# A change to a kernel

A Trainium2 kernel in raw Bass. Each change is traced through the code before it is run; then its result is given, and at the end why.

## The inputs

The reference program's inputs, by name, type and shape:

~~~text
L0_attn_x: float32 [1, 2048, 512]
L0_attn_W_qkv: float32 [512, 1536]
L0_attn_b_qkv: float32 [1536]
L0_attn_W_out: float32 [512, 512]
L0_attn_b_out: float32 [512]
L0_ffn_W1: float32 [2048, 512]
L0_ffn_W2: float32 [512, 2048]
L0_ffn_W3: float32 [2048, 512]
L0_c: float32 [1, 512]
L0_wmod: float32 [512, 3072]
L1_attn_Wq: float32 [512, 512]
L1_attn_bq: float32 [512]
L1_attn_Wk: float32 [512, 512]
L1_attn_bk: float32 [512]
L1_attn_Wv: float32 [512, 512]
L1_attn_bv: float32 [512]
L1_attn_Wo: float32 [512, 512]
L1_attn_bo: float32 [512]
L1_ffn_gate_w: float32 [1408, 512]
L1_ffn_up_w: float32 [1408, 512]
L1_ffn_down_w: float32 [512, 1408]
L1_ffn_gate_s: float32 [1408]
L1_ffn_up_s: float32 [1408]
L1_ffn_down_s: float32 [512]
L1_c: float32 [1, 512]
L1_wmod: float32 [512, 3072]
~~~

## The kernel

This version passes the check below. Parts that the changes do not touch are left out, as marked.

~~~python
from contextlib import ExitStack
import concourse.bass as bass
from concourse import mybir
F32 = mybir.dt.float32
F32R = mybir.dt.float32r
BF16 = mybir.dt.bfloat16
ALU = mybir.AluOpType
ACT = mybir.ActivationFunctionType
AX_X = mybir.AxisListType.X
P = 128
S = 2048
D = 512
# ... lines 13 to 15 left out
KT = D // P
T = S // P
NB = S // 512
# ... lines 19 to 26 left out
def build_program(nc, a, out):
    with ExitStack() as whole:
# ... lines 29 to 31 left out
        def sem(ctx, name):
            def give_back():
                nc.clear_and_free_semaphores(held.pop(id(ctx)))
                nc.all_engine_barrier()
            if id(ctx) not in held:
                held[id(ctx)] = []
                if ctx is not whole:
                    ctx.callback(give_back)
            held[id(ctx)].append(nc.alloc_semaphore(name))
            return held[id(ctx)][-1]
        def dram(name, shape, dt=F32):
            return nc.dram_tensor(name, shape, dt).ap()
        stored = sem(whole, "output_stored")
        banks = whole.enter_context(nc.psum_tensor("banks", [P, 8, 512], F32))
        bank = [banks[:, i, :] for i in range(8)]
        ident = sb(whole, "ident", [P, P])
        hadamard = sb(whole, "hadamard", [P, P], F32R)
        mod_cols = sb(whole, "mod_cols", [P, 2, 6, KT])
        tokens_a = sb(whole, "tokens_a", [P, T, D])
        early = sb(whole, "early_weights", [P, KT * D])
        early_loaded = sem(whole, "early_loaded")
# ... lines 53 to 59 stand in the diff
        w2_mixed = dram("w2_mixed", [H0, D])
        gates = dram("gates", [2 * 2, D])
        max_dram = dram("max_dram", [2, 2 * 4 * TB, P])
        def tile_rows(ap):
            return ap.rearrange("(t p) d -> p t d", p=P)
        def load_early_projection(sp, w, layer):
            sp.dma_start(early_square, tile_rows(w)).then_inc(early_loaded, 16)
            sp.dma_start(early_gate[:], gates[2 * layer:2 * layer + 1, :].broadcast_to([P, D])).then_inc(early_loaded, 16)
        def load_early_pair(sp, gate_w, up_w):
            for m, w in enumerate((gate_w, up_w)):
                sp.dma_start(early_pair[:, m, :, :], tile_rows(w)[:, :, 0:2 * P]).then_inc(early_loaded, 16)
        class Norm:
            def __init__(self, ctx, tag, src, shift, scale, ht_hi, ht_lo, used=None, zbufs=2, alloc=None, z=None, places=(0,) * NB, casts=False, z_of=None, h_of=None, ht_of=None):
                alloc = alloc or (lambda *what: sb(ctx, *what))
                self.used = used
                self.places, self.casts = places, casts
                self.src, self.shift, self.scale, self.ht = src, shift, scale, (ht_hi, ht_lo)
                self.stats = alloc(tag + "stats", [P, TB, 6])
                self.mv = alloc(tag + "mv", [P, 2, TB, 2])
                self.ve = alloc(tag + "ve", [P, 2, TB])
                self.std = alloc(tag + "std", [P, 2, TB])
# ... lines 81 to 86 left out
                self.ht_of = ht_of or (lambda b: [half[:, :, self.cols(b)] for half in self.ht])
# ... lines 88 to 99 left out
            def half_stats_vector(self, dve, b, half):
                for t in (2 * half, 2 * half + 1):
                    nc.vector.bn_stats(self.stats[:, t, :], self.src(b, t)).then_inc(self.stats_done, 1)
            def stats_vector(self, dve, b, halves=(0, 1)):
                q, base = b % 2, 10 * b
                for half in halves:
                    self.half_stats_vector(dve, b, half)
# ... lines 107 to 116 left out
            def z_vector(self, dve, b):
# ... lines 118 to 123 left out
                for t in range(TB):
                    nc.vector.tensor_scalar(self.z_of(b)[:, t, :], self.src(b, t), self.mv[:, q, t, 0:1],
                                            self.rstd[:, q, t:t + 1], ALU.subtract,
                                            ALU.mult).then_inc(self.z_ready, 1)
# ... lines 128 to 156 left out
            def split_vector(self, dve, b):
                for k in range(KT):
# ... lines 159 to 163 left out
                    nc.vector.tensor_tensor(self.ht_of(b)[1][:, k, :], self.h_of(b)[:, i % 2, :],
                                            self.ht_of(b)[0][:, k, :], ALU.subtract).then_inc(self.ht_ready, 1)
# ... lines 166 to 177 left out
            return mm
        def project_out(ctx, alloc, tag, next_w, bias, src, src_ready, res_ready, there, raw=early_square):
            gate = early_gate[:]
            w_hi = alloc(tag + "w_hi", [P, KT, D], F32R)
            w_lo = alloc(tag + "w_lo", [P, KT, D], F32R)
            c_hi = alloc(tag + "c_hi", [P, 2, G, 2 * P], F32R)
            c_lo = alloc(tag + "c_lo", [P, 2, G, 2 * P], F32R)
            bias_row = alloc(tag + "bias", [P, D])
            bias_loaded = sem(ctx, tag + "bias_loaded")
            gated = sem(ctx, tag + "w_gated_s")
            bias_gated = sem(ctx, tag + "bias_gated")
            w_hi_s = sem(ctx, tag + "w_hi_s")
            merged = sem(ctx, tag + "merged")
            w_ready = sem(ctx, tag + "w_ready")
            hi_s = sem(ctx, tag + "c_hi_s")
            c_ready = sem(ctx, tag + "c_ready")
            xb_ready = sem(ctx, tag + "xb_ready")
            proj = sem(ctx, tag + "proj")
            x_ready = sem(ctx, tag + "x_ready")
            class Parts:
# ... lines 198 to 203 stand in the diff
                    sp.wait_ge(w_ready, KT)
                    load_early_pair(sp, *next_w)
                def weights_scalar(act):
                    for k in range(KT):
                        act.wait_ge(gated, k + 1)
                        nc.scalar.copy(w_hi[:, k, :], raw[:, k, :]).then_inc(w_hi_s, 1)
                def bias_vector(dve):
                    dve.wait_ge(bias_loaded, 16)
                    nc.vector.tensor_tensor(bias_row[:], bias_row[:], gate, ALU.mult).then_inc(bias_gated, 1)
                def merged_tensor(pe, k, left):
                    nc.tensor.matmul(bank[2 + k][:], left, raw[:, k, :], start=True, stop=True).then_inc(merged, 1)
                def merged_scalar(act):
                    for k in range(KT):
                        act.wait_ge(merged, k + 1)
                        nc.scalar.copy(w_hi[:, k, :], bank[2 + k][:]).then_inc(w_hi_s, 1)
                def merged_vector(dve, ks):
                    for k in ks:
                        dve.wait_ge(w_hi_s, k + 1)
                        nc.vector.tensor_tensor(w_lo[:, k, :], bank[2 + k][:], w_hi[:, k, :], ALU.subtract).then_inc(w_ready, 1)
                def weights_vector(dve):
                    def lo(k):
                        dve.wait_ge(w_hi_s, k + 1)
                        nc.vector.tensor_tensor(w_lo[:, k, :], raw[:, k, :], w_hi[:, k, :], ALU.subtract).then_inc(w_ready, 1)
                    dve.wait_ge(early_loaded, there)
                    for k in range(KT):
                        nc.vector.tensor_tensor(raw[:, k, :], raw[:, k, :], gate, ALU.mult).then_inc(gated, 1)
                        if k:
                            lo(k - 1)
                    lo(KT - 1)
                    dve.wait_ge(bias_loaded, 16)
                    nc.vector.tensor_tensor(bias_row[:], bias_row[:], gate, ALU.mult).then_inc(bias_gated, 1)
                def bias_gpsimd(pool):
                    pool.wait_ge(bias_gated, 1)
# ... lines 237 to 257 stand in the diff
                    src_ready(act, i // 2)
                    if i >= 2:
                        act.wait_ge(proj, 2 * (i - 1))
                    nc.scalar.copy(c_hi[:, i % 2, :, :], Parts.half(i)).then_inc(hi_s, 1)
                def lo_vector(dve, i):
                    dve.wait_ge(hi_s, i + 1)
                    nc.vector.tensor_tensor(c_lo[:, i % 2, :, :], Parts.half(i), c_hi[:, i % 2, :, :],
                                            ALU.subtract).then_inc(c_ready, 1)
                def tensor(pe, i):
                    pe.wait_ge(c_ready, i + 1)
                    for t in range(2):
                        n = 2 * i + t
                        if n >= 4:
                            pe.wait_ge(x_ready, n - 3)
                        c = slice(P * t, P * t + P)
                        for g in range(G):
                            if n == 0:
                                pe.wait_ge(w_ready, g + 1)
                            mm = product(bank[2 + n % 4][:], lambda _: (c_hi[:, i % 2, g, c], c_lo[:, i % 2, g, c]),
                                         lambda _: (w_hi[:, g, :], w_lo[:, g, :]), 1, first=(g == 0), last=(g == G - 1))
                        mm.then_inc(proj, 1)
# ... lines 279 to 283 left out
            return Parts
        def nothing(engine, b, part):
            pass
        def projection_and_norm(out_p, norm, ffn, more_tensor=nothing, more_vector=nothing, prepared=1, behind=None):
            def tensor(pe):
                for b in range(NB):
                    for part in range(2):
                        if b + 1 < NB:
                            more_tensor(pe, b + 1, part)
                        out_p.tensor(pe, 2 * b + part)
# ... lines 294 to 296 left out
            def scalar(act):
                if prepared > 1:
                    act.wait_ge(out_p.parts_ready, prepared)
                for b in range(NB):
                    if 2 * b + 1 >= prepared:
                        out_p.hi_scalar(act, 2 * b + 1)
                    if b:
                        norm.std_scalar(act, b - 1)
                    if b + 1 < NB:
                        out_p.hi_scalar(act, 2 * b + 2)
# ... lines 307 to 313 left out
            def statistics(dve, b):
                dve.wait_ge(out_p.ready, TB * (b + 1))
                norm.stats_vector(dve, b)
                norm.z_vector(dve, b)
            def vector(dve):
                for b in range(NB):
                    if 2 * b + 1 >= prepared:
                        out_p.lo_vector(dve, 2 * b + 1)
                    if b:
                        out_p.add_vector(dve, 2 * b - 1)
# ... lines 324 to 329 left out
                    out_p.add_vector(dve, 2 * b)
                    if b + 1 < NB:
                        out_p.lo_vector(dve, 2 * b + 2)
                        if b:
                            norm.split_vector(dve, b - 1)
                dve.wait_ge(out_p.ready, TB * NB - 2)
                norm.half_stats_vector(dve, NB - 1, 0)
                out_p.add_vector(dve, 2 * NB - 1)
                dve.wait_ge(out_p.ready, TB * NB)
                norm.stats_vector(dve, NB - 1, halves=(1,))
# ... lines 340 to 343 left out
        def feed_forward(ctx, alloc, first, tag, layer, there, gate_w, up_w, down_w, hidden, out_p, norm, used=None,
# ... lines 345 to 360 left out
            gate = tokens_b[:, 6656:6656 + D]
# ... lines 362 to 366 left out
            pieces = [half[:, :].rearrange("p (m k d) -> p m k d", m=4, k=KT) for half in (first, second)]
# ... lines 368 to 400 left out
            class Stage:
                upped, hidden_made, downed, added = up_mm, hid_s, down_mm, x_added
                units, blocks = ubase[-1], len(steps)
                def sync(sp):
                    sp.wait_ge(out_p.parts_ready, 2 * NB)
                    sp.dma_start(gate, gates[2 * layer + 1:2 * layer + 2, :].broadcast_to([P, D])).then_inc(gate_loaded, 16)
                    for s, seg in enumerate(segs):
# ... lines 408 to 414 left out
                        if s == 1 and next_w is not None:
                            sp.wait_ge(gu_ready, gu_before(1))
                            sp.dma_start(early_square, tile_rows(next_w)).then_inc(early_loaded, 16)
                        if s == 0 and not mixed:
                            sp.dma_start(gs[:], gate_s).then_inc(scales_loaded, 16)
                            sp.dma_start(us[:], up_s).then_inc(scales_loaded, 16)
                            sp.dma_start(drow, down_s.broadcast_to([P, D])).then_inc(scales_loaded, 16)
# ... lines 422 to 435 left out
                def tensor(pe, last_norm, behind):
# ... lines 437 to 446 left out
                    def up(k):
# ... lines 448 to 451 left out
                        for c in range(len(segs[s])):
# ... lines 453 to 455 left out
                            elif u == 1:
                                pe.wait_ge(out_p.ready, T - 2)
# ... lines 458 to 500 left out
                def first_weights_scalar(act):
                    act.wait_ge(early_loaded, there)
# ... lines 503 to 506 left out
                def first_weights_gpsimd(pool):
                    for piece, (m, ks) in enumerate(gu_pieces(0)):
                        pool.wait_ge(gu_hi, piece + 1)
                        nc.gpsimd.tensor_tensor(wl[m][0][:, ks, :], raws(0)[m][:, ks, :], wh[m][0][:, ks, :],
                                                ALU.subtract).then_inc(gu_ready, 1)
                def first_down_scalar(act):
                    act.wait_ge(out_p.multiplied, T)
# ... lines 514 to 564 left out
                def vector(dve, last_split, behind):
                    def down_halves(s):
                        if mixed:
                            dve.wait_ge(b_hi_s, s + 1)
                            nc.vector.tensor_tensor(dl[:, s % 2, :, :], raw_d, dh[:, s % 2, :, :], ALU.subtract).then_inc(b_ready, 1)
                        else:
                            dve.wait_ge(d_loaded, 16 * (s + 1))
                    def weights(s):
                        w = len(segs[s]) * P
                        for piece, (m, ks) in enumerate(gu_pieces(s)):
                            dve.wait_ge(gu_hi, gu_before(s) + piece + 1)
                            nc.vector.tensor_tensor(wl[m][s % 2][:, ks, 0:w], raws(s)[m][:, ks, 0:w],
                                                    wh[m][s % 2][:, ks, 0:w], ALU.subtract).then_inc(gu_ready, 1)
                        down_halves(s)
                    def down_weights(s, c):
# ... lines 580 to 585 left out
                        nc.vector.tensor_tensor(down[:, c, :], src, drow, ALU.mult).then_inc(down_s_, 1)
# ... lines 587 to 589 left out
                        nc.vector.tensor_tensor(dl[:, s % 2, c, :], down[:, c, :], dh[:, s % 2, c, :],
                                                ALU.subtract).then_inc(d_ready, 1)
                    def hidden_lo(k, c):
                        u = ubase[k] + c
                        dve.wait_ge(hh_s, u + 1)
                        nc.vector.tensor_tensor(hl[:, k % 2, c, :], act_[:, u % 2, :], hh[:, k % 2, c, :],
                                                ALU.subtract).then_inc(hl_s, 1)
# ... lines 597 to 607 left out
                    if mixed:
                        nc.vector.tensor_scalar(drow, gate, float(H0) ** -0.5, None, ALU.mult).then_inc(drow_ready, 1)
                    else:
                        dve.wait_ge(scales_loaded, 48)
                        nc.vector.tensor_tensor(drow, drow, gate, ALU.mult).then_inc(drow_ready, 1)
                    dve.wait_ge(drow_ready, 1)
                    late = None
                    for k, (s, b) in enumerate(steps):
# ... lines 616 to 622 left out
                        for c, ch in enumerate(segs[s]):
# ... lines 624 to 629 left out
                            if mixed:
                                nc.vector.tensor_tensor(act_[:, u % 2, :], up_bank, silu[:, u % 2, :],
                                                        ALU.mult).then_inc(hid_s, 1)
                            else:
                                nc.vector.scalar_tensor_tensor(out=act_[:, u % 2, :], in0=up_bank,
                                                               scalar=us[:, ch:ch + 1], in1=silu[:, u % 2, :],
                                                               op0=ALU.mult, op1=ALU.mult).then_inc(hid_s, 1)
# ... lines 637 to 657 left out
        def linear_projections(ctx, alloc, kv, k_sum, before):
            qt = tokens_b[:, :].rearrange("p (g t) -> p g t", g=G)
            ht = [[alloc(f"ht5_{part}{q}", [P, KT, 512], F32R) for part in ("hi", "lo")] for q in range(2)]
            w_hi = alloc("w5_hi", [P, 3, KT, D], F32R)
            w_lo = alloc("w5_lo", [P, 3, KT, D], F32R)
# ... lines 663 to 679 left out
            w_ready = sem(ctx, "w5_ready")
# ... lines 681 to 698 left out
            def load_decay(sp, b):
                sp.dma_start(decay_row[:], a["decay_row"][:, 512 * b:512 * b + 512].broadcast_to([P, 512])).then_inc(decay_loaded[b], 16)
            class Stage:
# ... lines 702 to 710 left out
                def first_scalar(act):
                    norm.h_scalar(act, 0)
                    act.wait_ge(early_loaded, QUERY1)
                    act.wait_ge(before.upped, before.units)
                    for k in range(KT):
                        nc.scalar.copy(w_hi[:, 0, k, :], w_raw[0][:, k, :]).then_inc(w_hi_ready, 1)
                def first_vector(dve):
                    norm.split_vector(dve, 0)
                def sync(sp):
                    sp.wait_ge(before.downed, TB * (before.blocks - NB))
                    sp.dma_start(bq[:], a["bq"]).then_inc(small_loaded, 16)
                    sp.dma_start(bk[:], a["bk"].broadcast_to([P, D])).then_inc(small_loaded, 16)
                    sp.dma_start(bv[:], a["bv"].broadcast_to([P, D])).then_inc(small_loaded, 16)
# ... lines 724 to 730 left out
                    sp.wait_ge(w_ready, KT)
# ... lines 732 to 735 left out
                def gpsimd(pool):
                    for k in range(KT):
                        pool.wait_ge(w_hi_ready, k + 1)
                        nc.gpsimd.tensor_tensor(w_lo[:, 0, k, :], w_raw[0][:, k, :], w_hi[:, 0, k, :],
                                                ALU.subtract).then_inc(w_ready, 1)
                    pool.wait_ge(early_loaded, OUT1)
                    for k in range(KT):
                        nc.gpsimd.tensor_tensor(early_square[:, k, :], early_square[:, k, :], early_gate[:], ALU.mult)
                def tensor(pe):
# ... lines 745 to 753 left out
                    def item(b, m):
# ... lines 755 to 761 left out
                        def chunk_ready(k):
                            pe.wait_ge(norm.ht_ready, KT * b + k + 1)
                            if b == 0:
                                pe.wait_ge(w_ready, k + 1)
                        dst = bank[2 + n % 4][:]
                        if m < G:
                            c = slice(P * m, P * m + P)
                            mm = product(dst, lambda k: (w_hi[:, 0, k, c], w_lo[:, 0, k, c]),
                                         lambda k: (norm.ht_of(b)[0][:, k, :], norm.ht_of(b)[1][:, k, :]), KT,
                                         before=chunk_ready if m == 0 else None)
                        else:
                            i = 1 + (m - G) % 2
                            if b == 0 and m < G + 2:
                                pe.wait_ge(w_ready, KT + i)
                            at = P * ((m - G) // 2)
                            c = slice(at, at + P)
                            mm = product(dst, lambda k: (norm.ht_of(b)[0][:, k, c], norm.ht_of(b)[1][:, k, c]),
                                         lambda k: (w_hi[:, i, k, :], w_lo[:, i, k, :]), KT)
# ... lines 780 to 786 left out
                def scalar(act):
# ... lines 788 to 802 left out
                    for i in (1, 2):
                        act.wait_ge(w_loaded[i], 16)
                        nc.scalar.copy(w_hi[:, i, :, :], w_raw[i]).then_inc(w_hi_ready, 1)
# ... lines 806 to 809 left out
                def vector(dve):
                    def weights(i):
                        dve.wait_ge(w_hi_ready, KT + i)
                        dve.wait_ge(w_ready, KT + i - 1)
                        nc.vector.tensor_tensor(w_lo[:, i, :, :], w_raw[i], w_hi[:, i, :, :],
                                                ALU.subtract).then_inc(w_ready, 1)
                    def item(b, m):
                        n = PER * b + m
                        if m < G:
# ... lines 819 to 821 left out
                            if b == 0 and m == 0:
                                dve.wait_ge(w_ready, KT + 2)
                            dve.wait_ge(q_relued, e + 1)
                            nc.vector.tensor_tensor(qt[:, m, 512 * b:512 * b + 512], q_relu[:, e % 2, :],
                                                    decay_row[:], ALU.mult).then_inc(read5, 1)
# ... lines 827 to 850 left out
                    for g in range(G):
                        src = bank[6 + g // 2][:, (g % 2) * kv_cols:(g % 2 + 1) * kv_cols]
                        nc.vector.tensor_tensor(kv[:, g, :], src[:, 0:P], bd_mask[:], ALU.mult)
                        nc.vector.tensor_scalar(k_sum[:, g, :], head_mask[:, g, :], src[:, P:P + 1], None, ALU.mult)
            return Stage
        kv_cols = P + 2
        with ExitStack() as ctx:
# ... lines 858 to 872 left out
            w_hi = sb(mem, "qkv_w_hi", [P, 3, KT, D], F32R)
            w_lo = sb(mem, "qkv_w_lo", [P, 3, KT, D], F32R)
# ... lines 875 to 905 left out
            w_ready = sem(ctx, "w_ready")
# ... lines 907 to 925 left out
            KB = 1024
# ... lines 927 to 934 left out
            qst = [place(f"qst{i}", [P, 4, 512], F32R, at * KB) for i, at in enumerate((0, 24, 40, 64))]
            kst = [place(f"kst{i}", [P, 4, 512], F32R, at * KB) for i, at in enumerate((8, 16, 32, 48, 56, 72, 80))]
            probs = place("probs", [P, PS, 4, 512], F32, 88 * KB)
            pairs_own = place("pairs_own", [P, 4, 512], F32, 120 * KB)
            pairs = [early_square, pairs_own]
            ones = place("ones", [P, HD], F32, 128 * KB)
            turned_rec = place("turned_rec", [P, TB * 4], F32, 128 * KB + 4 * HD)
# ... lines 942 to 944 left out
            NQ = G * NB
# ... lines 946 to 955 left out
            score_mm = sem(ctx, "score_mm")
# ... lines 957 to 965 left out
            def quads_before(n):
                g, j = divmod(n, NB)
                return g * (2 * NB * (NB + 1)) + 2 * j * (j + 1)
# ... lines 969 to 972 left out
            for n in range(NQ):
# ... lines 974 to 977 left out
            slots.append((NQ - 1, tiles_of(NQ - 1)))
            slot_at = {slot: at for at, slot in enumerate(slots)}
            turn_at = [slot_at[(n, tiles_of(n))] for n in range(NQ)]
# ... lines 981 to 985 left out
            QUADS = quads_before(NQ)
            def schedule():
                done, per_quad = PRELUDE, []
                goals = [(quads_before(n) - LEAD, turn_at[n] + 1) for n in range(1, NQ)]
                for q in range(QUADS):
                    free = max(n for n in range(NQ) if n < QS or quads_before(n - QS + 1) + AFTER_LOAD <= q)
                    limit = slot_at[(free + 1, 0)] if free + 1 < NQ else len(slots)
# ... lines 993 to 1004 left out
            quad_of_turn = [next((q for q in range(QUADS) if turn_at[n] in max_of_quad[q]), -1) for n in range(NQ)]
            steps = [(n, i) for n in range(NQ) for i in range(2 * (n % NB + 1))]
# ... lines 1007 to 1049 left out
            def max_vector(dve, slot):
# ... lines 1051 to 1053 left out
                if i == tiles_of(n):
# ... lines 1055 to 1059 left out
                    nc.vector.tensor_tensor(max_rows[:, 1, :], turned_max, max_rows[:, 0, :].bitcast(F32),
                                            ALU.subtract).then_inc(max_read, 1)
# ... lines 1062 to 1077 left out
            def qkv_sync(sp):
# ... lines 1079 to 1098 left out
                sp.dma_start(bias_v[:], a["v_bias"].broadcast_to([P, D])).then_inc(bias_loaded, 16)
# ... lines 1100 to 1106 left out
            def qkv_gpsimd(pool):
# ... lines 1108 to 1121 left out
                pool.dma_start(gates.rearrange("(one r) d -> one r d", one=1),
# ... lines 1123 to 1126 left out
            def qkv_tensor(pe):
# ... lines 1128 to 1155 left out
                def item(b, m):
# ... lines 1157 to 1162 left out
                    if b == 0 and m % G == 0 and m:
                        pe.wait_ge(w_ready, KT + m // G)
                    def chunk_ready(k):
                        pe.wait_ge(norm.ht_ready, KT * b + k + 1)
                        if b == 0:
                            pe.wait_ge(w_ready, k + 1)
# ... lines 1169 to 1171 left out
                    if m < 2 * G:
                        i, c = m // G, slice(P * (m % G), P * (m % G) + P)
                        mm = product(dst, lambda k: (w_hi[:, i, k, c], w_lo[:, i, k, c]),
                                     lambda k: (ht_hi[:, k, cols], ht_lo[:, k, cols]), KT,
                                     before=chunk_ready if m == 0 else None, behind=maxima)
                    else:
                        at = cols.start + P * (m - 2 * G)
                        c = slice(at, at + P)
                        mm = product(dst, lambda k: (ht_hi[:, k, c], ht_lo[:, k, c]),
                                     lambda k: (w_hi[:, 2, k, :], w_lo[:, 2, k, :]), KT, behind=maxima)
# ... lines 1182 to 1189 left out
            def qkv_scalar(act):
# ... lines 1191 to 1210 left out
                def weights(i):
                    if i == 0:
                        for k in range(KT):
                            act.wait_ge(w_chunk_loaded[k], 16)
                            nc.scalar.copy(w_hi[:, 0, k, :], w_raw[0][:, k, :]).then_inc(w_hi_ready, 1)
                        return
                    act.wait_ge(w_loaded[i], 16)
                    nc.scalar.copy(w_hi[:, i, :, :], w_raw[i]).then_inc(w_hi_ready, 1)
# ... lines 1219 to 1231 left out
            def qkv_vector(dve):
# ... lines 1233 to 1236 left out
                def take_sum(i):
# ... lines 1238 to 1248 left out
                    nc.vector.tensor_scalar(gate_sign, bank[7][:], 0.0, 2.0, ALU.is_ge, ALU.mult).then_inc(gate_step, 1)
                    nc.vector.tensor_scalar(gate_size[:], bank[7][:], -1.0, 0.25, ALU.mult, ALU.max).then_inc(gate_step, 1)
# ... lines 1251 to 1253 left out
                    nc.vector.scalar_tensor_tensor(out=gate_rows[:, l, int(vec == GB), :], in0=gate_sign,
                                                   scalar=-1.0, in1=gate_size[:], op0=ALU.add,
                                                   op1=ALU.mult).then_inc(gate_step, 1)
                    dve.wait_ge(gate_step, done + 4)
                    dve.sem_inc(mod_read, 1)
                def item(b, m):
# ... lines 1260 to 1263 left out
                    if m < 2 * G:
# ... lines 1265 to 1270 left out
                        nc.vector.scalar_tensor_tensor(out=out_lo[:, e % 2, :], in0=src,
                                                       scalar=bias_cols[:, m:m + 1], in1=out_hi[:, e % 2, :],
                                                       op0=ALU.add, op1=ALU.subtract).then_inc(qkv_out, 1)
# ... lines 1274 to 1284 left out
                def weights(i):
                    if i == 0:
                        for k in range(KT):
                            dve.wait_ge(w_hi_ready, k + 1)
                            nc.vector.tensor_tensor(w_lo[:, 0, k, :], w_raw[0][:, k, :], w_hi[:, 0, k, :],
                                                    ALU.subtract).then_inc(w_ready, 1)
                        return
                    dve.wait_ge(w_hi_ready, KT + i)
                    nc.vector.tensor_tensor(w_lo[:, i, :, :], w_raw[i], w_hi[:, i, :, :],
                                            ALU.subtract).then_inc(w_ready, 1)
                dve.wait_ge(csilu_ready, 1)
                nc.vector.tensor_copy(cwide[:], csilu[:].unsqueeze(3).broadcast_to([P, 2, KT, 32])).then_inc(cwide_ready, 1)
# ... lines 1297 to 1314 left out
            def attend_sync(sp):
                def load(n):
                    g, j = divmod(n, NB)
                    cols = slice(512 * j, 512 * j + 512)
                    if n >= QS:
                        sp.wait_ge(score_mm, 4 * quads_before(n - QS + 1))
# ... lines 1321 to 1331 left out
                    for part, (qs, ks) in enumerate(((q_hi, k_hi), (q_hi, k_lo), (q_lo, k_hi))):
                        rows = slice(HD * part, HD * part + HD)
                        sp.dma_start(qst[n % QS][rows, :, :].bitcast(F32),
                                     qs[g, :, cols].rearrange("(h d) t -> d h t", h=4)).then_inc(q_loaded[n % QS], 16)
                        sp.dma_start(kst[n % KS][rows, :, :].bitcast(F32),
                                     ks[g, :, cols].rearrange("(h d) t -> d h t", h=4)).then_inc(k_loaded[n % KS], 16)
                def rows_of_max(n):
                    sp.wait_ge(rows_ready, n + 1)
                    if n >= QS:
                        sp.wait_ge(score_mm, 4 * quads_before(n - QS + 1))
                    sp.dma_start(max_dram[n % 2].rearrange("(part ht) q -> ht part q", part=2),
                                 max_rows[:].bitcast(F32)).then_inc(rows_stored, 16)
                    sp.wait_ge(rows_stored, 16 * (n + 1))
                    sp.dma_start(qst[n % QS][BIASROW:BIASROW + 2, :, :].bitcast(F32),
                                 max_dram[n % 2].rearrange("(part h t) q -> part h (t q)", part=2, h=4)
                                 ).then_inc(max_stored[n % QS], 16)
                for n in range(3):
                    load(n)
                rows_of_max(0)
                load(3)
# ... lines 1352 to 1361 stand in the diff
                sp.dma_start(early_gate[:], gates[0:1, :].broadcast_to([P, D])).then_inc(early_loaded, 16)
                for b in range(NB):
                    rows = slice(TB * b, TB * b + TB)
# ... lines 1365 to 1372 stand in the diff
                SLICES = D // FW
                def load_columns(c):
                    pool.dma_start(fw[c % 2], w2[:, :, FW * c:FW * c + FW]).then_inc(fw_loaded, 16)
                def butterfly(step):
                    c, r, odd = step // 8, step % 8 // 2, step % 2
                    if step % 8 == 0:
                        pool.wait_ge(fw_loaded, 16 * (c + 1))
                        if c:
                            pool.wait_ge(fw_stored, 16 * c)
                    elif odd == 0:
                        pool.wait_ge(fw_step, step)
                    half = 1 << r
                    src = fw[(c + r) % 2].rearrange("p (a b h) d -> p a b (h d)", b=2, h=half)
                    dst = fw[(c + r + 1) % 2].rearrange("p (a b h) d -> p a b (h d)", b=2, h=half)
                    nc.gpsimd.tensor_tensor(dst[:, :, odd, :], src[:, :, 0, :], src[:, :, 1, :],
                                            ALU.subtract if odd else ALU.add).then_inc(fw_step, 1)
                    if step % 8 == 7:
                        pool.wait_ge(fw_step, step + 1)
                        pool.dma_start(w2m[:, :, FW * c:FW * c + FW], fw[c % 2]).then_inc(fw_stored, 16)
                        if c + 1 < SLICES:
                            load_columns(c + 1)
                def add_pair(s):
                    o, c0 = pair_index[s], pair_column(s)
                    if o >= 2:
                        pool.wait_ge(pairs_used, o - 1)
                    for h in range(4):
                        pool.wait_ge(exp_done, 4 * (2 * s + 1) + h + 1)
                        nc.gpsimd.tensor_tensor(pairs[o % 2][:, h, c0:512], probs[:, 2 * s % PS, h, c0:512],
                                                probs[:, (2 * s + 1) % PS, h, c0:512], ALU.add).then_inc(pair_ready, 1)
                pool.wait_ge(qkv_done, PER * NB)
                pool.wait_ge(qkv_out, PER * NB)
                nc.gpsimd.memset(ones[:], 1.0).then_inc(ones_ready, 1)
                for i in range(2, KS):
                    pool.wait_ge(ones_ready, i + 1)
                    nc.gpsimd.memset(kst[i][BIASROW:BIASROW + 2, :, :].bitcast(F32), 1.0).then_inc(ones_ready, 1)
                pool.wait_ge(ones_ready, KS + 1)
                mixed_at = {n: c for c, n in enumerate((0, 1, 2, 4, 5, 6, 8, 9))}
                load_columns(0)
                for s, (n, i) in enumerate(steps):
                    if s in pair_index:
                        add_pair(s)
# ... lines 1414 to 1419 stand in the diff
                    return P * max(kt - TB * (n % NB), 0)
                def score(s, half, h):
                    n, i = steps[s]
                    g, j = divmod(n, NB)
                    kt = 2 * i + half
                    sh = 4 * (2 * s + half) + h
                    if i == half == h == 0:
                        pe.wait_ge(max_stored[n % QS], 16 * (n // QS + 1))
                        pe.wait_ge(ones_ready, n + 1 if n < 2 else KS + 1)
                    t = kt - TB * j
                    c0 = min(first_column(n, kt), 2 * P)
                    dst = score_bank(sh)
                    if WIDE_FROM + 3 <= sh < WIDE_FROM + 6:
                        pe.wait_ge(max_read, len(slots))
                    elif sh >= WIDE_FROM + 6:
                        pe.wait_ge(exp_done, sh - 5)
                    elif sh >= 3:
                        pe.wait_ge(exp_done, sh - 2)
                    else:
                        pe.wait_ge(qkv_out, PER * NB - 2 + sh)
# ... lines 1440 to 1446 left out
                    mm.then_inc(score_mm, 1)
                def phase(s, half):
                    tiles = max_of_quad[2 * s + half]
                    for h in range(4):
                        score(s, half, h)
# ... lines 1452 to 1461 left out
                def context(s):
# ... lines 1463 to 1472 left out
                    for half in range(2):
                        q, kt = 2 * s + half, 2 * i + half
                        c0 = first_column(n, kt)
                        pe.wait_ge(exp_done, 4 * q + 4)
                        for h in range(4):
                            at = HD * (4 * g + h)
                            mm = nc.tensor.matmul(bank[6][HD * h:HD * h + HD, c0:512], v[:, kt, at:at + HD],
                                                  probs[:, q % PS, h, c0:512], start=(kt == 0),
                                                  stop=(last and half == 1))
                        if paired:
                            if diagonal and half == 0:
# ... lines 1484 to 1489 left out
                    for half in range(2):
                        q, kt = 2 * s + half, 2 * i + half
# ... lines 1492 to 1511 left out
            def attend_scalar(act):
                for s, (n, i) in enumerate(steps):
                    for half in range(2):
                        q = 2 * s + half
                        c0 = P * max(2 * i + half - TB * (n % NB), 0)
                        for h in range(4):
                            sh = 4 * q + h
                            act.wait_ge(score_mm, sh + 1)
# ... lines 1520 to 1525 left out
            def attend_vector(dve):
                def final_tile(n):
                    return pairs_own[:, 0, :] if n == NQ - 1 else early_gate[:]
                def finalize(n, part):
                    g, j = divmod(n, NB)
                    tile = final_tile(n)
                    if part == 0:
                        dve.wait_ge(probs_read, quads_before(n + 1))
                        dve.wait_ge(pairs_used, pair_index[steps.index((n, 2 * j + 1))] + 1)
                        nc.vector.transpose(tile, bank[7][:]).then_inc(fin_step, 1)
                    elif part == 1:
                        dve.wait_ge(fin_step, 3 * n + 1)
                        nc.vector.reciprocal(turned_rec[:], tile.rearrange("p (b a) -> p b a", a=32)[:, :, 0]).then_inc(fin_step, 1)
                    elif part == 2:
                        dve.wait_ge(fin_step, 3 * n + 2)
                        nc.vector.transpose(tile, turned_rec[:].unsqueeze(2).broadcast_to([P, 4 * TB, 32])).then_inc(fin_step, 1)
                    else:
                        dve.wait_ge(fin_step, 3 * n + 3)
                        if n == 3 * NB:
                            dve.wait_ge(fw_stored, 16 * (D // FW))
                        nc.vector.tensor_tensor(ctx0[:, g, 512 * j:512 * j + 512], bank[6][:], tile,
                                                ALU.mult).then_inc(ctx_done, 1)
                for s, (n, i) in enumerate(steps):
                    for slot in max_of_quad[2 * s]:
                        max_vector(dve, slot)
                    tiles = max_of_quad[2 * s + 1]
                    for part in range(4):
                        if n and i == 0:
# ... lines 1554 to 1570 stand in the diff
                                ctx0, lambda engine, b: engine.wait_ge(ctx_done, NQ - NB + 1 + b),
                                lambda pool, t: pool.wait_ge(res_loaded[t // TB], 16), OUT0, raw0)
            norm2 = Norm(ctx, "n2_", lambda b, t: x[:, TB * b + t, :], mod_cols[:, 0, SB, :],
                         mod_cols[:, 0, CB, :], h2_hi, h2_lo, zbufs=1, alloc=alloc, places=(0, 0, 6, 4), casts=True)
            forward = feed_forward(ctx, alloc, alloc("f0_w_first", [P, 4 * KT * 2 * P], F32R), "f0_", 0, FFN0,
                                   a["w1t"], a["w3t"], w2_mixed, H0, out_p, norm2, next_w=a["w_qkv1"][0])
            both.close()
            layer1 = ExitStack()
            kv = sb(layer1, "kv", [P, G, P])
            k_sum = sb(layer1, "k_sum", [P, G, 32])
            third_map = {"ht5_hi0": 8, "ht5_lo0": 16, "ht5_hi1": 32, "ht5_lo1": 40, "w5_hi": 64, "w5_lo": 88, "w5_raw1": 112,
                         "n3_z": 112, "w5_raw2": 120, "bk": 48, "bv": 50, "decay_row": 56, "bd_mask": 58, "head_mask": 58.5,
                         "decay_col": 59, "bq": 59.25, "q_relu": 0, "k_biased": 4, "v_tile": 24, "k_tile": 52, "n3_h": 60,
                         "n3_stats": 128.5, "n3_mv": 128.625, "n3_ve": 128.75, "n3_std": 128.875, "n3_rstd": 129}
            linear = linear_projections(ctx, lambda name, shape, dt=F32: place(name, shape, dt, int(third_map[name] * KB)),
                                        kv, k_sum, forward)
            on_tensor, on_scalar, on_vector = projection_and_norm(out_p, norm2, forward, prepared=2, behind=linear)
            with nc.Block() as block:
                @block.sync
                def _(sp):
                    qkv_sync(sp)
# ... lines 1592 to 1594 left out
                def _(pool):
                    qkv_gpsimd(pool)
                    attend_gpsimd(pool)
                    out_p.bias_gpsimd(pool)
# ... lines 1599 to 1618 left out
        with layer1 as ffn:
# ... lines 1620 to 1623 left out
            with ExitStack() as ctx:
# ... lines 1625 to 1635 left out
                with ExitStack() as mem:
                    def alloc(name, shape, dt=F32):
                        return sb(mem, name, shape, dt)
                    out_p = project_out(ctx, alloc, "o1_", (a["gate_wt"], a["up_wt"]), a["b_out1"],
                                        at, lambda act, b: act.wait_ge(at_ready, G * (b + 1)),
                                        lambda pool, t: None, OUT1)
# ... lines 1642 to 1644 left out
                forward = feed_forward(ctx, lambda *what: sb(ffn, *what), first_w, "f1_", 1, FFN1, a["gate_wt"], a["up_wt"], a["down_wt"], H1,
                                       out_p, norm, lambda act: act.wait_ge(zb_mm, G * NB),
# ... lines 1647 to 1659 left out
                def attend(dve, i):
# ... lines 1661 to 1663 left out
                    nc.vector.tensor_tensor(here, zb_bank(i), here, ALU.mult).then_inc(at_ready, 1)
# ... lines 1665 to 1669 left out
                on_tensor, on_scalar, on_vector = projection_and_norm(out_p, norm, forward,
                                                                      in_two_parts(zb_step), in_two_parts(attend))
                with nc.Block() as block:
                    @block.sync
                    def _(sp):
                        out_p.sync(sp)
                        sp.dma_start(pattern, a["spread"][:, 0:G * P]).then_inc(spread_loaded, 16)
                        sp.dma_start(of_block[:], a["spread"][:, G * P:G * P + NB]).then_inc(spread_loaded, 16)
                        out_p.next_sync(sp)
                        forward.sync(sp)
                    @block.gpsimd
                    def _(pool):
                        pool.wait_ge(spread_loaded, 32)
                        for b in range(NB):
                            nc.gpsimd.tensor_scalar(spread[:, b, :], pattern, of_block[:, b:b + 1], None,
                                                    ALU.mult).then_inc(spread_ready, 1)
                        out_p.bias_gpsimd(pool)
                        forward.first_weights_gpsimd(pool)
                    @block.tensor
                    def _(pe):
# ... lines 1690 to 1698 left out
                        for g in range(G):
                            if g == 0:
                                pe.wait_ge(kv_copied, 1)
                            out_p.merged_tensor(pe, g, kv_t[:, P * g:P * g + P])
# ... lines 1703 to 1706 left out
                    def _(act):
                        act.wait_ge(kv_turned, 1)
                        nc.scalar.copy(kv_t, bank[6][:]).then_inc(kv_copied, 1)
                        out_p.merged_scalar(act)
                        out_p.hi_scalar(act, 0)
                        on_scalar(act)
                    @block.vector
                    def _(dve):
                        out_p.bias_vector(dve)
# ... lines 1716 to 1722 left out
                        nc.vector.tensor_tensor(z_lo[:], z_sum, z_hi[:], ALU.subtract).then_inc(z_step, 1)
                        out_p.merged_vector(dve, range(0, 1))
                        for i in range(G):
                            attend(dve, i)
                        out_p.merged_vector(dve, range(1, KT))
                        out_p.lo_vector(dve, 0)
# ... lines 1729 to 1751 left out
def kernel(**inputs):
# ... lines 1753 to 1759 left out
    row = lambda m: np.asarray(m).reshape(1, -1)
    arrays = {
# ... lines 1762 to 1764 left out
        "v_bias": row(b[:, 2]),
        "w_out0": inputs["L0_attn_W_out"], "b_out0": row(inputs["L0_attn_b_out"]),
# ... lines 1767 to 1770 left out
        "bq": flat(inputs["L1_attn_bq"]), "bk": row(inputs["L1_attn_bk"]), "bv": row(inputs["L1_attn_bv"]),
        "w_out1": np.asarray(inputs["L1_attn_Wo"]).T, "b_out1": row(inputs["L1_attn_bo"]),
# ... lines 1773 to 1775 left out
        "down_s": row(inputs["L1_ffn_down_s"]),
# ... lines 1777 to 1788 left out
~~~

## The check

Each version is built for the chip and then run in the instruction-level simulator with its race detector on. The run must end, and the outputs must be finite and agree with the reference within bounds. A version can fail by a data race, a semaphore race, a deadlock, NaN or inf, wrong values, a read of memory that it has not written, or a refusal by the build. The simulator fills memory that was never written with NaN and refuses most reads of bytes that still belong to an earlier tile.

## Change 1, to the kernel above

~~~diff
--- before.py
+++ after.py
@@ -53,7 +53,7 @@
         early_square = early[:].rearrange("p (k d) -> p k d", k=KT)
         early_pair = early[:].rearrange("p (m k d) -> p m k d", m=2, k=KT)
         early_gate = sb(whole, "early_gate", [P, D])
-        OUT0, FFN0, QUERY1, OUT1, FFN1 = 32, 64, 80, 112, 144
+        OUT0, FFN0, QUERY1, OUT1, FFN1 = 48, 80, 96, 128, 160
         x = tokens_a
         SA, CA, GA, SB, CB, GB = range(6)
         q_hi, q_lo, k_hi, k_lo = (dram(n, [G, P, S]) for n in ("q_hi", "q_lo", "k_hi", "k_lo"))
@@ -198,6 +198,7 @@
                 ready = x_ready
                 parts_ready = c_ready
                 multiplied = proj
+                bias_multiplied = bias_gated
                 def sync(sp):
                     sp.dma_start(bias_row[:], bias.broadcast_to([P, D])).then_inc(bias_loaded, 16)
                 def next_sync(sp):
@@ -237,21 +238,30 @@
                     for t in range(T):
                         res_ready(pool, t)
                         nc.gpsimd.tensor_tensor(x[:, t, :], x[:, t, :], bias_row[:], ALU.add).then_inc(xb_ready, 1)
-                def prepare_vector(dve, halves):
+                def gate_gpsimd(pool, k, row):
+                    if k == 0:
+                        pool.wait_ge(early_loaded, there - 16)
+                    nc.gpsimd.tensor_tensor(raw[:, k, :], raw[:, k, :], row, ALU.mult).then_inc(gated, 1)
+                def weight_hi_vector(dve, k):
+                    dve.wait_ge(gated, k + 1)
+                    nc.vector.tensor_copy(w_hi[:, k, :], raw[:, k, :]).then_inc(w_hi_s, 1)
+                def weight_lo_gpsimd(pool, k):
+                    pool.wait_ge(w_hi_s, k + 1)
+                    if k == 0:
+                        pool.wait_ge(gated, KT)
+                    nc.gpsimd.tensor_tensor(w_lo[:, k, :], raw[:, k, :], w_hi[:, k, :], ALU.subtract).then_inc(w_ready, 1)
+                def context_hi_vector(dve, i):
+                    src_ready(dve, i // 2)
+                    nc.vector.tensor_copy(c_hi[:, i % 2, :, :], Parts.half(i)).then_inc(hi_s, 1)
+                def context_lo_gpsimd(pool, i):
+                    pool.wait_ge(hi_s, i + 1)
+                    nc.gpsimd.tensor_tensor(c_lo[:, i % 2, :, :], Parts.half(i), c_hi[:, i % 2, :, :],
+                                            ALU.subtract).then_inc(c_ready, 1)
+                def rest_vector(dve):
                     dve.wait_ge(early_loaded, there)
-                    for k in range(KT):
-                        nc.vector.tensor_tensor(raw[:, k, :], raw[:, k, :], gate, ALU.mult).then_inc(gated, 1)
-                    for k in range(KT):
-                        dve.wait_ge(gated, k + 1)
-                        nc.vector.tensor_copy(w_hi[:, k, :], raw[:, k, :]).then_inc(w_hi_s, 1)
-                    for k in range(KT):
-                        dve.wait_ge(w_hi_s, k + 1)
-                        nc.vector.tensor_tensor(w_lo[:, k, :], raw[:, k, :], w_hi[:, k, :], ALU.subtract).then_inc(w_ready, 1)
-                    for i in range(halves):
-                        src_ready(dve, i // 2)
-                        nc.vector.tensor_copy(c_hi[:, i % 2, :, :], Parts.half(i)).then_inc(hi_s, 1)
-                        Parts.lo_vector(dve, i)
                     Parts.bias_vector(dve)
+                    dve.wait_ge(c_ready, 1)
+                    Parts.lo_vector(dve, 1)
                 def half(i):
                     return src[:, :, 2 * P * i:2 * P * i + 2 * P]
                 def hi_scalar(act, i):
@@ -1352,10 +1362,10 @@
                 loads = [(quads_before(n - QS + 1), 1, n) for n in range(QS, NQ)]
                 turns = [(quad_of_turn[n], 0, n) for n in range(1, NQ)]
                 for at, is_load, n in sorted(loads + turns):
-                    if n == NQ - 1 and not is_load:
-                        sp.wait_ge(score_mm, 4 * quads_before(NQ - NB))
+                    (load if is_load else rows_of_max)(n)
+                    if n == NQ - 1 and is_load:
                         sp.dma_start(raw0, tile_rows(a["w_out0"])).then_inc(early_loaded, 16)
-                    (load if is_load else rows_of_max)(n)
+                        sp.dma_start(gate_row, gates[0:1, :].broadcast_to([P, D])).then_inc(early_loaded, 16)
                 sp.wait_ge(score_mm, 4 * quads_before(NQ - 1))
                 out_p.sync(sp)
                 sp.wait_ge(ctx_done, NQ - 1)
@@ -1365,8 +1375,14 @@
                     sp.wait_ge(probs_read, quads_before(NQ - 1) + TB * (b + 1))
                     sp.dma_start(x[:, rows, :], tile_rows(a["L0_attn_x"])[:, rows, :]).then_inc(res_loaded[b], 16)
                 sp.wait_ge(pairs_used, len(pair_index))
+                sp.wait_ge(out_p.bias_multiplied, 1)
                 out_p.next_sync(sp)
                 forward.sync(sp)
+            GATED = {(12, 1): (0, 1), (13, 2): (2, 3)}
+            WEIGHT_HI = {(13, 1): (0,), (13, 2): (1,), (14, 0): (2, 3)}
+            WEIGHT_LO = {(13, 3): (0, 1), (14, 0): (2,), (14, 1): (3,)}
+            CONTEXT_HI = {(14, 1): (0,), (14, 3): (1,)}
+            CONTEXT_LO = {(14, 2): (0,)}
             def attend_gpsimd(pool):
                 w2 = a["w2t"].rearrange("(c p) d -> p c d", p=P)
                 w2m = w2_mixed.rearrange("(c p) d -> p c d", p=P)
@@ -1414,6 +1430,12 @@
                     if not off_diagonal(s) and n in mixed_at:
                         for step in range(0, 3) if i == 2 * (n % NB) else range(3, 8):
                             butterfly(8 * mixed_at[n] + step)
+                    for k in GATED.get((n, i), ()):
+                        out_p.gate_gpsimd(pool, k, gate_row)
+                    for k in WEIGHT_LO.get((n, i), ()):
+                        out_p.weight_lo_gpsimd(pool, k)
+                    for half in CONTEXT_LO.get((n, i), ()):
+                        out_p.context_lo_gpsimd(pool, half)
                 pool.wait_ge(fw_stored, 16 * (D // FW))
             def attend_tensor(pe):
                 def first_column(n, kt):
@@ -1554,17 +1576,22 @@
                             finalize(n - 1, part)
                         for slot in tiles[len(tiles) * part // 4:len(tiles) * (part + 1) // 4]:
                             max_vector(dve, slot)
-                out_p.prepare_vector(dve, 2)
+                    for k in WEIGHT_HI.get((n, i), ()):
+                        out_p.weight_hi_vector(dve, k)
+                    for half in CONTEXT_HI.get((n, i), ()):
+                        out_p.context_hi_vector(dve, half)
+                out_p.rest_vector(dve)
                 for part in range(4):
                     finalize(NQ - 1, part)
             second_map = {"o0_c_hi": 0, "f0_hid_hi": 0, "f0_w_first": 8 * KB, "o0_c_lo": 24 * KB, "f0_hid_lo": 24 * KB,
                           "o0_raw": 32 * KB, "n2_z": 32 * KB, "f0_w_second": 32 * KB, "o0_bias": 40 * KB, "n2_h": 42 * KB,
                           "n2_stats": 46 * KB, "n2_mv": 46 * KB + 96, "n2_ve": 46 * KB + 160, "n2_std": 46 * KB + 192,
-                          "n2_rstd": 46 * KB + 224, "o0_w_hi": 48 * KB, "f0_d_hi": 48 * KB, "o0_w_lo": 56 * KB,
+                          "n2_rstd": 46 * KB + 224, "o0_w_hi": 48 * KB, "f0_d_hi": 48 * KB, "o0_w_lo": 56 * KB, "o0_gate": 56 * KB,
                           "f0_d_lo": 56 * KB, "h2_hi": 64 * KB, "h2_lo": 96 * KB}
             def alloc(name, shape, dt=F32):
                 return place(name, shape, dt, second_map[name])
             res_loaded = [sem(ctx, f"res_loaded{b}") for b in range(NB)]
+            gate_row = alloc("o0_gate", [P, D])[:]
             raw0 = alloc("o0_raw", [P, KT * D])[:].rearrange("p (k d) -> p k d", k=KT)
             h2_hi, h2_lo = (alloc(n, [P, KT, S], F32R) for n in ("h2_hi", "h2_lo"))
             out_p = project_out(ctx, alloc, "o0_", (a["w1t"], a["w3t"]), a["b_out0"],
~~~

### Trace

1. Hunks in order.
- OUT0..FFN1 each rise by 16.
- `Parts` gains `bias_multiplied = bias_gated`.
- `prepare_vector` is replaced by `gate_gpsimd`, `weight_hi_vector`, `weight_lo_gpsimd`, `context_hi_vector`, `context_lo_gpsimd` and `rest_vector`. These touch raw0, w_hi, w_lo, c_hi, c_lo and gated, w_hi_s, w_ready, hi_s, c_ready.
- In `attend_sync` the raw0 load moves behind `load(15)`, and a gate_row load joins it, both on early_loaded.
- SP gains a wait on bias_gated before `next_sync`, and five step tables appear.
- The pool and vector step loops call the new pieces.
- `second_map` gains "o0_gate" at 56 KB, and gate_row is allocated there.

2. early_loaded count. raw0, gate_row and early_gate give 16 each, so 48 = OUT0. The pair gives 80, w_qkv1 gives 96, and the next projection's two loads give 128, then 160. All constants match.

3. Can the pool's `early_loaded >= there - 16` (32) be met by the early_gate load instead? That load follows `sp.wait_ge(ctx_done, NQ - 1)`. ctx_done 15 comes from finalize(14) at vector step (15,0). Vector passed `dve.wait_ge(gated, k + 1)` at (13,1) before that, which needs the pool beyond its wait. The third load therefore starts after the wait is over, and 32 means both first loads landed whole. In the other direction, can the pair loads meet `early_loaded >= 48` in `rest_vector`? `sp.wait_ge(out_p.bias_multiplied, 1)` stands before `next_sync`, and the bias product follows the 48 wait on vector. That added line is needed, since w_ready now comes from the pool, and it closes the question.

4. Memory of the new early writes, in KB (tiles 8 KB; the 4 and 7 listed places taken as QS and KS). raw 32-40 is kst2, loaded for n=2, 9. gate_row 56-58 is kst4, loaded for n=4, 11. w_hi 48-56 is kst3, n=3, 10. w_lo 56-64 is kst4. `load(15)` waits `score_mm >= 4 * quads_before(12)`, so scores of n <= 11 are complete before SP issues raw0 and gate_row. Loads 12..15 go to kst5, kst6, kst0, kst1 (72, 80, 8, 16) and qst 0, 24, 40, 64. None touches 32-40 or 48-64. w_hi and w_lo writes follow `gated`, which follows those loads, so they inherit the order.

5. c_hi 0-8 is qst0, last used by n=12; c_lo 24-32 is qst1, n=13. c_hi half 0 is written at vector (14,1). Vector ran finalize(13) at (14,0), which waits `probs_read >= quads_before(14)`, so the PE has finished the scores of n=12 and n=13. Pool writes c_lo half 0 at (14,2) after `hi_s >= 1`, later still. Half 1 of c_lo is vector's own. Bias 40-42 is qst2 (n=14): SP first waits `4 * quads_before(NQ - 1)`.

6. gate_row shares 56-58 with w_lo[:,0,:]. Can pool overwrite the row while a gate product reads it? Program order alone is not the argument. `if k == 0: pool.wait_ge(gated, KT)` waits for all four products, issued at (12,1) for k=0,1 and (13,2) for k=2,3; the first w_lo is at (13,3). The same wait orders pool's own raw writes before its reads. Chunks 1..3 come behind it.

7. Source of gate_row: `gates` in DRAM. The pool stores it in `qkv_gpsimd`; the wait for that store is in left-out lines, so it is not shown. If pool waits there, the order reaches SP through ones_ready to the PE (`KS + 1` for n >= 2) and score_mm. The old early_gate load, which comes later, has no printed gates wait either. This stays a small residue.

8. ctx0 reads: half(0) and half(1) cover columns 0-511, block j=0, written by n=0, 4, 8, 12. `src_ready(dve, 0)` waits ctx_done >= 13, exactly through n=12. Pool reads after hi_s and inherits that. Columns of n=13, 14 and 15 are disjoint.

9. Waiting cycles.
- Pool at (12,1) waits for SP to reach `load(15)`, which needs scores of n <= 11 and the earlier turns. Vector makes those turns in quads before its first new wait, at the end of (13,1). Pool's pair sums through (12,1) are already issued. No cycle.
- Vector (13,2) needs gated 2, from (12,1).
- Pool (13,3) needs w_hi_s 2, from vector (13,2).
- Vector (14,0) first runs finalize(13), which needs the pair of (13,3). `add_pair(s)` stands ahead of WEIGHT_LO in that pool step, and w_hi_s 2 is already there. It then needs gated 4, from pool (13,2).
- Pool (14,0) needs w_hi_s 3 from the end of vector (14,0), with its own pair issued first. Pool (14,1) needs 4.
- Pool (14,2) needs hi_s 1 from vector (14,1).
- `rest_vector` needs early_gate: ctx_done 15 is already made at (15,0), and SP's other waits are on scores, on turns that vector has already made in its steps and on its own row stores. It then needs c_ready 1, from pool (14,2). SP's bias wait needs only the bias product, which stands ahead of that wait in `rest_vector`.

10. c_ready has two writers now: pool for i=0, vector for i=1. `dve.wait_ge(c_ready, 1)` puts vector's second. ACT starts hi_s increments only behind `parts_ready >= 2`. Each remaining semaphore has one writer at a time: gated and w_ready pool, w_hi_s vector.

11. PE start of the projection. c_ready 1 now arrives at n=14, so does it still protect banks 2 to 5? It no longer implies vector is finished. The printed `context` waits `exp_done >= 4*q + 4` for every quad, the last included, so ACT reads are over. Vector's max reads are closed by `max_read >= len(slots)` in `score`. Tensor(0) also waits `w_ready` g+1 for each chunk. Banks 6 and 7, still read by finalize(15), are outside 2..5.

12. Later reuse of raw: n2_z at 32-40 is written by vector while pool might read raw for w_lo? Statistics wait x_ready, behind PE products that waited w_ready 4. Closed. early_square is also pairs[0]; SP waits pairs_used before refilling it. `ACT` reads the pair only after early_loaded reaches 80, which is behind the bias wait.

13. Legality and names. The new Pool tensor_tensor calls take only SBUF operands, F32 and F32R, with three-dimensional patterns for half(i); the same engine already does F32 minus F32R in `first_weights_gpsimd`. `gate_row`, `raw0` and `out_p` are closure names bound before the block runs. The only printed caller of `prepare_vector` is gone. Table keys exist: n=12 has i 0..1, n=13 0..3, n=14 0..5. Each k appears once per table, and halves 0, 1 once. gate_row is placed over existing space, so nothing grows.

14. Weighing: every new access has a closing wait. The riskiest is w_lo chunk 0 over gate_row, closed by `pool.wait_ge(gated, KT)`; second is the early_loaded sharing, closed by the bias wait. Residual risk lies in the unseen gates store and schedule lines. The forecast is a pass; were it to fail, a race would be likeliest.

Verdict before the run: it passes the check (chance of passing: 86 in 100).

### Result

The version passed the check. It also gave the right result on a Trainium2 chip.

## Why change 1 passed

A near version failed with a semaphore race:

~~~text
SemaphoreRace: SP (I-363) increments semaphore 101:early_loaded from 48 to 64 and is not ordered after DVE (I-15599)'s wait for it >= 48, which can be met by SP (I-352) (incremented it to 48) and also by this update: on hardware the wait may pass after either.
~~~

From that version to this one:

~~~diff
--- before.py
+++ after.py
@@ -199,4 +199,5 @@
                 parts_ready = c_ready
                 multiplied = proj
+                bias_multiplied = bias_gated
                 def sync(sp):
                     sp.dma_start(bias_row[:], bias.broadcast_to([P, D])).then_inc(bias_loaded, 16)
@@ -1375,4 +1376,5 @@
                     sp.dma_start(x[:, rows, :], tile_rows(a["L0_attn_x"])[:, rows, :]).then_inc(res_loaded[b], 16)
                 sp.wait_ge(pairs_used, len(pair_index))
+                sp.wait_ge(out_p.bias_multiplied, 1)
                 out_p.next_sync(sp)
                 forward.sync(sp)
~~~

The place that the near version shows can break is the shared count of `early_loaded`. The removed `prepare_vector` waited for it on the Vector engine and then made `w_ready` itself, so `sp.wait_ge(w_ready, KT)` in `next_sync` put the pair loads after that wait. Now `weight_lo_gpsimd` makes `w_ready`, and the Pool has waited only for `there - 16` = 32. Vector's wait for 48 in `rest_vector` is off that chain.

`sp.wait_ge(out_p.bias_multiplied, 1)` restores the order: the bias product follows the wait for 48, so SP cannot add the pair's 16 before it has passed.

The near version lacks that line and its alias. Its message says SP's increment from 48 to 64, which fits the first load of `load_early_pair`, is not ordered after DVE's wait for 48; likely that is the wait in `rest_vector`. The rule behind the message: a wait that a later increment can also meet is a race if that increment is ordered neither after the wait nor after the increments that the wait counted. The DMA page gives the chip's reason: each DMA adds its 16 piecemeal, so another DMA's early completions can fill the count before `early_gate` has landed. That harm on the chip was not run.

The Pool's wait for 32 is safe: the third load needs `ctx_done` 15, which vector makes after passing `gated` 1.

The trace in hindsight. The forecast was right. Step 3 decided it: it asked whether the pair loads can meet the wait for 48 and closed that with the `bias_multiplied` line, the very line the near version lacks. Recounted: 48, 80, 96, 128, 160; kst slots 2, 3, 4 last loaded for n = 9, 10, 11; `gate_row` over the first 2 KB of w_lo. Step 7 rested on left-out lines for the store of `gates`, and step 9's claim about the turns rested on the left-out schedule. The passing run settles both doubts for the checker, and the chip gave the right result. Step 14 ranked the `gate_row` overlap above the semaphore; the near run proves only the semaphore risk, while removing the `gated` wait was not run.

To carry over. When work moves to another engine, check whether the semaphore it signals had also ordered a later DMA increment behind the old engine's wait on a shared count; if so, find the line that now gives that order, or one that orders the increment after those that the wait counted.
